# A change to a kernel

A Trainium2 kernel in raw Bass. Each change is traced through the code before it is run; then its result is given, and at the end why.

## The inputs

The reference program's inputs, by name, type and shape:

~~~text
L0_attn_hidden_states: float32 [8, 256, 256]
L0_attn_Wq: float32 [2048, 256]
L0_attn_Wk: float32 [2048, 256]
L0_attn_Wv: float32 [2048, 256]
L0_attn_Wg: float32 [2048, 256]
L0_attn_Wo: float32 [256, 2048]
L0_attn_Ws1: float32 [16, 256]
L0_attn_Ws2: float32 [1024, 16]
L0_attn_bs2: float32 [1024]
L0_attn_g_norm_weight: float32 [128]
L0_ffn_gate_W_packed: int32 [2048, 128]
L0_ffn_gate_scales: float32 [2048, 8]
L0_ffn_up_W_packed: int32 [2048, 128]
L0_ffn_up_scales: float32 [2048, 8]
L0_ffn_down_W_packed: int32 [256, 1024]
L0_ffn_down_scales: float32 [256, 64]
~~~

## The kernel

This version passes the check below. Parts that the changes do not touch are left out, as marked.

~~~python
from contextlib import ExitStack
import numpy as np
import concourse.bass as bass
from concourse import mybir
F32 = mybir.dt.float32
F32R = mybir.dt.float32r
F16 = mybir.dt.float16
I32 = mybir.dt.int32
ALU = mybir.AluOpType
ACT = mybir.ActivationFunctionType
AX_X = mybir.AxisListType.X
P = 128
B, T, D = 8, 256, 256
H, DK, DV, M = 16, 128, 128, 64
# ... lines 15 to 17 left out
BP = B // 2
TOK = 2 * T
KT = D // P
NT = TOK // P
NF = MLP // HP
EPS = 1e-5
CLAMP = 32.0
SCALE = DK ** -0.5
GELU_A, GELU_C = 0.044715, 0.7978845608028654
# ... lines 27 to 32 stand in the diff
        def sb(name, shape, dt=F32):
            return ctx.enter_context(nc.sbuf_tensor(name, shape, dt))
        def sem(name):
            return ctx.enter_context(nc.semaphore(name))
        acc = sb("acc", [P, BP * NT, D])
        xh = sb("xh", [P, KT, B * T], F32R)
        xl = sb("xl", [P, KT, B * T], F32R)
        wqk = [sb(f"wqk_{s}", [P, KT, 512], F32R) for s in ("hi", "lo")]
        wvg = [sb(f"wvg_{s}", [P, KT, 512], F32R) for s in ("hi", "lo")]
        wgu = [sb(f"wgu_{s}", [P, KT, 512], F32R) for s in ("hi", "lo")]
        wod = [sb(f"wod_{s}", [P, 4, D], F32R) for s in ("hi", "lo")]
        raw = sb("raw", [P, KT * 1024])
# ... lines 45 to 50 stand in the diff
        gn = sb("gn", [P, 1])
        rope = sb("rope", [P, 2, T])
        mask_a = sb("mask_a", [P, 2, P])
        mask_w = sb("mask_w", [P, 2, P])
        ident = sb("ident", [P, P])
        esT = [sb(f"esT{i}", [P, TOK]) for i in range(2)]
# ... lines 57 to 62 left out
        vS = [sb(f"vS{i}", [P, NT, 256]) for i in range(2)]
# ... lines 64 to 70 left out
        og = sb("og", [P, NT * 256])
        ogT = [[sb(f"ogT_{s}{h}", [P, TOK], F32R) for h in range(2)] for s in ("hi", "lo")]
        inter = [[sb(f"inter_{s}{e}", [P, TOK], F32R) for e in range(2)] for s in ("hi", "lo")]
# ... lines 74 to 87 left out
        bank = [ctx.enter_context(nc.psum_tensor(f"bank{i}", [P, 512], F32)) for i in range(8)]
        pj = bank[0:4]
        sc = bank[4:6]
        rg = bank[6:8]
        x_in = [sem(f"x_in{i}") for i in range(BP)]
        raw_in, packed_in, scaled_in, ws2_in = sem("raw_in"), sem("packed_in"), sem("scaled_in"), sem("ws2_in")
        ws1_in, const_in, out_sent = sem("ws1_in"), sem("const_in"), sem("out_sent")
        A_full, S_full, W_full, E_full = sem("A_full"), sem("S_full"), sem("W_full"), sem("E_full")
        ok_full, K_full, pT_full, o_full, ogT_full, out_full = (
            sem("ok_full"), sem("K_full"), sem("pT_full"), sem("o_full"), sem("ogT_full"), sem("out_full"))
        vg_full, qk_full, ffn_full = sem("vg_full"), sem("qk_full"), sem("ffn_full")
        xT_full, h1_full = sem("xT_full"), sem("h1_full")
        ws2_hi = sem("ws2_hi")
        scales_set, out_w, gn_half = sem("scales_set"), sem("out_w"), sem("gn_half")
        A_off, W_off, v_ready, gtanh, p_ready, osq_done = (
            sem("A_off"), sem("W_off"), sem("v_ready"), sem("gtanh"), sem("p_ready"), sem("osq_done"))
        ogT_hi, ff_sq, ff_tanh, inter_hi = sem("ogT_hi"), sem("ff_sq"), sem("ff_tanh"), sem("inter_hi")
        swapped, es_ready, J_ready, w_hi = sem("swapped"), sem("es_ready"), sem("J_ready"), sem("w_hi")
        xh_done, h1_done, ws1_hi = sem("xh_done"), sem("h1_done"), sem("ws1_hi")
        A_diag, W_diag, G_ready, okz_done, mx_done = (
            sem("A_diag"), sem("W_diag"), sem("G_ready"), sem("okz_done"), sem("mx_done"))
        rs_done, rs2_done, ms_done, msn_done, mse_done, scal_done = (
            sem("rs_done"), sem("rs2_done"), sem("ms_done"), sem("msn_done"),
            sem("mse_done"), sem("scal_done"))
        og_done, ogT_lo, acc_done, qe_ready = sem("og_done"), sem("ogT_lo"), sem("acc_done"), sem("qe_ready")
        ff_arg, ff_gelu, inter_done = sem("ff_arg"), sem("ff_gelu"), sem("inter_done")
        cos_done, sin_done, clip_done, scan_done, enz_ready = (
            sem("cos_done"), sem("sin_done"), sem("clip_done"), sem("scan_done"), sem("enz_ready"))
        code_step = sem("code_step")
        ws2_lo, h1_lo = sem("ws2_lo"), sem("h1_lo")
        bn_done, mv_done, var_done, xn_done, xl_done = (
            sem("bn_done"), sem("mv_done"), sem("var_done"), sem("xn_done"), sem("xl_done"))
# ... lines 120 to 125 stand in the diff
        raw_k = raw[:, :].rearrange("p (k n) -> p k n", k=KT)
# ... lines 127 to 135 stand in the diff
                eng.wait_ge(s, value)
        def tokens(bp, tile=None):
            return slice(bp * TOK, (bp + 1) * TOK) if tile is None else slice(
                bp * TOK + tile * P, bp * TOK + (tile + 1) * P)
        def each_stage(eng, stage):
            for hp in range(HP):
                for bp in range(BP):
                    stage(hp, bp, hp == bp == 0, hp == HP - 1 and bp == BP - 1)
        def three(pe, dst, stat, mov, start, stop):
            pe.matmul(dst, stat[0], mov[0], start=start, stop=False)
            pe.matmul(dst, stat[0], mov[1], start=False, stop=False)
            return pe.matmul(dst, stat[1], mov[0], start=False, stop=stop)
# ... lines 148 to 165 stand in the diff
                sp.dma_start(ws2_raw[:, :], w_slot[hp + 1]).then_inc(ws2_in, 16)
                sp.dma_start(raw[:, :], w_qkvg[hp + 1]).then_inc(raw_in, 16)
                sp.dma_start(packed[:, :], w_packed[hp + 1]).then_inc(packed_in, 16)
                sp.dma_start(scaled[:, :], w_scaled[hp + 1]).then_inc(scaled_in, 16)
            for bp in range(BP):
                sp.wait_ge(acc_done, 2 * ((HP - 1) * BP + bp + 1))
                sp.dma_start(out_rows[:, bp * NT:(bp + 1) * NT, :],
                             acc[:, bp * NT:(bp + 1) * NT, :]).then_inc(out_sent, 16)
            sp.wait_ge(out_sent, 16 * BP)
        @block.tensor
        def _(pe):
            def project_vg(n, bp, hp, i, free):
                if i == 0:
                    wait(pe, w_lo, 4 * hp + W_VG + 1)
                if free:
                    pe.wait_ge(ff_gelu if i % 2 == 0 else inter_done, 2 * (n - 1) + i // 2 + 1)
                for k in range(KT):
                    mm = three(pe, pj[i][:, :], [a[:, k, tokens(bp, i)] for a in xhl],
                               [w[:, k, :] for w in wvg], k == 0, k == KT - 1)
                mm.then_inc(vg_full, 1)
            def project_qk(n, bp, hp, i):
                if i == 0:
                    wait(pe, w_lo, 4 * hp + W_QK + 1)
                pe.wait_ge(G_ready, 4 * n + i + 1)
                for k in range(KT):
                    mm = three(pe, pj[i][:, :], [w[:, k, i * P:(i + 1) * P] for w in wqk],
                               [a[:, k, tokens(bp)] for a in xhl], k == 0, k == KT - 1)
                mm.then_inc(qk_full, 1)
            def mlp_up(st, bp, hp, i):
                if i == 0:
                    wait(pe, w_lo, 4 * hp + W_GU + 1)
                pe.wait_ge(cos_done, 4 * st + i + 1)
                col = (i % 2 * 2 + i // 2) * P
                for k in range(KT):
                    mm = three(pe, pj[i][:, :], [w[:, k, col:col + P] for w in wgu],
                               [a[:, k, tokens(bp)] for a in xhl], k == 0, k == KT - 1)
                mm.then_inc(ffn_full, 1)
# ... lines 203 to 209 stand in the diff
                    mm = pe.transpose(dst[:, i * P:(i + 1) * P], src[:, i * P:(i + 1) * P], ident[:, :])
                mm.then_inc(E_full, 1)
            def scores(st, bp, i, hp):
# ... lines 213 to 215 left out
                dst = sc[b]
# ... lines 217 to 221 left out
            def slot_reads(st):
                pe.wait_ge(A_off, 4 * st + 4)
                pe.wait_ge(J_ready, st + 1)
# ... lines 225 to 260 left out
            def gated_transpose(done):
                pe.wait_ge(og_done, 2 * done)
                for h in range(2):
                    for i in range(NT):
                        mm = pe.transpose(rg[h][:, i * P:(i + 1) * P],
                                          og[:, i * 256 + h * DV:i * 256 + (h + 1) * DV], ident[:, :])
                    mm.then_inc(ogT_full, 1)
            def outputs(done, b, hp, free_okz):
                if b == 0:
# ... lines 270 to 272 left out
                    wait(pe, w_lo, 4 * hp + W_OD + 1)
                elif free_okz is not None:
                    pe.wait_ge(okz_done, free_okz)
                for tt in range(2):
                    cols = slice((2 * b + tt) * P, (2 * b + tt + 1) * P)
                    for s in range(4):
                        src = ogT if s < 2 else inter
                        mm = three(pe, rg[1 - b][:, tt * D:(tt + 1) * D],
# ... lines 281 to 348 stand in the diff
                    pe.wait_ge(A_off, 4 * st + 3)
# ... lines 350 to 410 stand in the diff
            gated_transpose(STEPS)
            outputs(STEPS, 0, HP - 1, None)
            outputs(STEPS, 1, HP - 1, None)
        @block.scalar
        def _(act):
            def split_hi(hp, which):
                if which == W_VG:
                    wait(act, vg_full, 16 * hp)
                    act.wait_ge(raw_in, 16 * hp + 16)
                    dst, src = wvg[0][:, :, :], raw_k[:, :, 512:1024]
                elif which == W_QK:
                    wait(act, qk_full, 16 * hp)
                    act.wait_ge(raw_in, 16 * hp + 16)
                    dst, src = wqk[0][:, :, :], raw_k[:, :, 0:512]
                elif which == W_GU:
                    wait(act, ffn_full, 16 * hp)
                    act.wait_ge(mlp_w, 2 * hp + 2)
                    dst, src = wgu[0][:, :, :], mlp_raw
# ... lines 429 to 438 left out
            def prepare_out(hp):
                act.wait_ge(w_lo, 4 * hp + W_QK + 1)
                act.activation(od_raw[:, 0:512], scaled[:, 768:1280], ACT.Copy, scale=gn[:, 0:1]).then_inc(out_w, 1)
            def split_slot(hp):
                wait(act, S_full, BP * hp)
                act.wait_ge(ws2_in, 16 * hp + 16)
                act.activation(ws2[:, :], ws2_raw[:, :], ACT.Copy).then_inc(ws2_hi, 1)
# ... lines 446 to 457 left out
            def slot_exp(n, par):
                act.wait_ge(clip_done, n + 1)
                act.activation(esT[par][:, :], esT[par][:, :], ACT.Exp).then_inc(es_ready, 1)
            def copy_J(n, src):
                act.wait_ge(E_full, n + 1)
                wait(act, ok_full, n)
                act.activation(esJ[:, :, :].rearrange("p n m -> p (n m)"), src, ACT.Copy).then_inc(J_ready, 1)
# ... lines 465 to 473 left out
            def off_diagonal(diag, done, dst, st, i, scale):
                act.wait_ge(diag, 4 * st + i + 1)
                act.activation(dst[i][:, 1, :], sc[i % 2][:, P:2 * P], ACT.Copy,
                               scale=scale).then_inc(done, 1)
            def square_o(st, b):
                act.wait_ge(o_full, 2 * st + b + 1)
                wait(act, ms_done, 2 * st + b)
                act.activation(osq[:, :], rg[b][:, :], ACT.Square).then_inc(osq_done, 1)
            def gated_hi(done, h):
                act.wait_ge(ogT_full, 2 * (done - 1) + h + 1)
                wait(act, out_full, 2 * (done - 1))
                act.activation(ogT[0][h][:, :], rg[h][:, :], ACT.Copy).then_inc(ogT_hi, 1)
            def gate_square(st, e):
                act.wait_ge(ffn_full, 4 * st + 2 * e + 1)
                wait(act, inter_done, 2 * (st - 1) + e + 1)
                act.activation(ffa[e][:, :], pj[2 * e][:, :], ACT.Square,
                               scale=GELU_A ** 0.5).then_inc(ff_sq, 1)
            def gate_tanh(st, e):
                act.wait_ge(ff_arg, 2 * st + e + 1)
                act.activation(ffb[e][:, :], ffb[e][:, :], ACT.Tanh, scale=GELU_C).then_inc(ff_tanh, 1)
            def hidden_hi(st, e):
# ... lines 495 to 547 stand in the diff
                    split_hi(hp + 1, W_VG)
                off_diagonal(*a_args, 2, SCALE)
                off_diagonal(*a_args, 3, SCALE)
                gate_square(st, 1)
                if not first:
# ... lines 553 to 567 stand in the diff
                    prepare_out(hp + 1)
                softmax_exp(st)
                if not last:
                    copy_v(st + 1, npar, 2)
                    copy_v(st + 1, npar, 3)
                hidden_hi(st, 0)
# ... lines 574 to 579 stand in the diff
                off_diagonal(*w_args, 1, 1.0)
                if bp == 3 and more:
                    split_hi(hp + 1, W_GU)
                if bp == 2 and more:
# ... lines 584 to 597 stand in the diff
            gated_hi(STEPS, 0)
            gated_hi(STEPS, 1)
        @block.vector
        def _(dve):
            cos = rope[:, 0, :].unsqueeze(1).to_broadcast([P, 2, T])
            sin = rope[:, 1, :].unsqueeze(1).to_broadcast([P, 2, T])
            def two(ap):
                return ap.rearrange("p (b t) -> p b t", b=2)
            def diagonal(full, done, dst, st, i, mask, used):
                dve.wait_ge(full, 4 * st + i + 1)
                wait(dve, *used)
                src = sc[i % 2][:, 0:3 * P].rearrange("p (n t) -> p n t", n=3)
                dve.tensor_tensor(dst[i][:, 0:3:2, :], src[:, 0:3:2, :], mask[:, :, :], ALU.mult).then_inc(done, 1)
# ... lines 611 to 641 left out
            def clip(n, par, src):
                dve.wait_ge(S_full, n + 1)
                wait(dve, W_full, 4 * (n - 1))
                wait(dve, scan_done, 2 * (n - 1))
                dve.tensor_scalar(esT[par][:, :], src, CLAMP, -CLAMP, ALU.min, ALU.max).then_inc(clip_done, 1)
            def gate_g(n, par, i):
                dve.wait_ge(gtanh, 4 * n + i + 1)
                if i == 0:
                    wait(dve, og_done, 2 * (n - 1))
                dve.scalar_tensor_tensor(out=G[par][:, i * 256:(i + 1) * 256], in0=th[i % 2][:, :], scalar=1.0,
                                         in1=pj[i][:, 256:512], op0=ALU.add, op1=ALU.mult).then_inc(G_ready, 1)
            def cumulate(n, par):
                dve.wait_ge(es_ready, n + 1)
                wait(dve, qe_ready, n - 1)
                for b in range(2):
                    c = slice(b * T, (b + 1) * T)
                    dve.tensor_tensor_scan(enzT[par][:, c], esT[par][:, c], esT[par][:, c], 0.0,
                                           ALU.add, ALU.max).then_inc(scan_done, 1)
            def invert(n, par, b):
                dve.wait_ge(scan_done, 2 * n + b + 1)
                c = slice(b * T, (b + 1) * T)
                dve.reciprocal(enzT[par][:, c], enzT[par][:, c]).then_inc(enz_ready, 1)
# ... lines 664 to 690 left out
            def gate_gelu(st, e):
                dve.wait_ge(ff_tanh, 2 * st + e + 1)
                dve.scalar_tensor_tensor(out=ffa[e][:, :], in0=ffb[e][:, :], scalar=1.0, in1=pj[2 * e][:, :],
                                         op0=ALU.add, op1=ALU.mult).then_inc(ff_gelu, 1)
# ... lines 695 to 702 left out
            def rope_cos(n, i):
                dve.wait_ge(swapped, 4 * n + i + 1)
                wait(dve, roped, 4 * n + i - 1)
                dve.tensor_tensor(two(ra[i % 2][:, :]), two(pj[i][:, :]), cos, ALU.mult).then_inc(cos_done, 1)
            def rope_sin(n, i):
                dve.tensor_tensor(two(xs[i % 2][:, :]), two(xs[i % 2][:, :]), sin, ALU.mult).then_inc(sin_done, 1)
            def decode(hp, part):
                if part == 0:
                    dve.wait_ge(packed_in, 16 * hp + 16)
                    ins = dve.tensor_scalar(packed[:, :], packed[:, :], 0xFF, None, ALU.bitwise_and)
                else:
                    dve.wait_ge(code_step, 5 * hp + part)
# ... lines 715 to 717 left out
                if part == 2:
                    ins = dve.tensor_scalar(packed[:, :], codes[:, :], 9, 0x0E000E00, ALU.logical_shift_left,
                                            ALU.bitwise_and)
                if part == 3:
                    ins = dve.tensor_scalar(codes[:, :], codes[:, :], 12, -0x7FFF8000, ALU.logical_shift_left,
                                            ALU.bitwise_and)
# ... lines 724 to 730 stand in the diff
                for i in range(NT):
                    dve.bn_stats(bns[:, i, :], acc[:, bp * NT + i, :]).then_inc(bn_done, 1)
                for i in range(NT):
                    dve.wait_ge(bn_done, bp * NT + i + 1)
                    if i == 0 and bp:
                        dve.wait_ge(xpow_done, bp)
# ... lines 737 to 752 stand in the diff
                dve.tensor_tensor(ws2[rows, :], ws2_raw[rows, :], ws2[rows, :].bitcast(F32),
                                   ALU.subtract).then_inc(ws2_lo, 4)
            def inner_lo(bp, src):
# ... lines 756 to 784 stand in the diff
                more = hp < HP - 1
                a_args = (A_full, A_diag, At, st)
# ... lines 787 to 815 stand in the diff
                    clip(st + 1, npar, sc[0][:, :])
                if not first:
# ... lines 818 to 835 stand in the diff
                    decode(hp + 1, 2)
                if bp == 3 and more:
                    decode(hp + 1, 4)
                if not last:
                    invert(st + 1, npar, 1)
                    gate_g(st + 1, npar, 2)
                softmax_inverse(st)
                if not first:
                    add_share(st, pbp, 1)
# ... lines 845 to 874 stand in the diff
                if bp == 2 and more:
                    decode(hp + 1, 3)
# ... lines 877 to 887 left out
        def _(pool):
            def split_lo(hp, which):
                pool.wait_ge(w_hi, 4 * hp + which + 1)
                if which == W_VG:
                    dst, src, hi = wvg[1][:, :, :], raw_k[:, :, 512:1024], wvg[0][:, :, :]
                elif which == W_QK:
                    dst, src, hi = wqk[1][:, :, :], raw_k[:, :, 0:512], wqk[0][:, :, :]
                elif which == W_GU:
                    dst, src, hi = wgu[1][:, :, :], mlp_raw, wgu[0][:, :, :]
                else:
                    dst, src, hi = (wod[1][:, :, :].rearrange("p s c -> p (s c)"), od_raw,
                                    wod[0][:, :, :].rearrange("p s c -> p (s c)"))
                pool.tensor_tensor(dst, src, hi.bitcast(F32), ALU.subtract).then_inc(w_lo, 1)
            def dequantise(hp, which):
# ... lines 902 to 909 left out
                else:
                    for e in range(2):
                        pool.tensor_tensor(od_raw[:, 512 + e * D:512 + (e + 1) * D], halves[:, 512:768, e],
                                           scaled[:, 512:768], ALU.mult).then_inc(down_w, 1)
            def rotate(n, i):
                pool.wait_ge(cos_done, 4 * n + i + 1)
                pool.wait_ge(sin_done, 4 * n + i + 1)
                wait(pool, A_full, 4 * n)
                pool.tensor_tensor(qkT[:, i, :], ra[i % 2][:, :], xs[i % 2][:, :], ALU.add).then_inc(roped, 1)
            def norm_pow(done):
                pool.wait_ge(mse_done, done)
                wait(pool, scal_done, done - 1)
                pool.tensor_tensor(rstd[:, :], mse[:, :], mhalf[:, :], ALU.pow).then_inc(pow_done, 1)
            def hidden_lo(st, e):
# ... lines 924 to 939 stand in the diff
            ins.then_inc(consts, 1)
            def x_pow(bp):
                pool.wait_ge(var_done, bp + 1)
                if bp:
# ... lines 944 to 975 stand in the diff
                hidden_lo(st, 1)
                if not last:
                    for i in range(4):
                        rotate(st + 1, i)
# ... lines 980 to 983 left out
def lay_out(a):
# ... lines 985 to 994 left out
    packed = np.concatenate([units(a["L0_ffn_gate_W_packed"]), units(a["L0_ffn_up_W_packed"]), down], axis=2)
# ... lines 996 to 999 left out
    scaled = np.concatenate([gs, us, ds, wo], axis=2)
# ... lines 1001 to 1012 left out
    cos, sin = np.cos(ang).astype(np.float32), np.sin(ang).astype(np.float32)
    return np.ascontiguousarray(np.stack([np.concatenate([cos, cos]), np.concatenate([-sin, sin])], axis=1))
# ... lines 1015 to 1021 stand in the diff
            for n, a in arrays.items()]
    out = nc.dram_tensor("out_0", (B, T, D), F32, kind="ExternalOutput").ap()
# ... lines 1024 to 1026 left out
~~~

## The check

Each version is built for the chip and then run in the instruction-level simulator with its race detector on. The run must end, and the outputs must be finite and agree with the reference within bounds. A version can fail by a data race, a semaphore race, a deadlock, NaN or inf, wrong values, a read of memory that it has not written, or a refusal by the build. The simulator fills memory that was never written with NaN and refuses most reads of bytes that still belong to an earlier tile. The race detector takes semaphore waits and drains, with what follows from them, as order. Queue order serves between TensorE's matmuls and transposes, except in the row-tile case below; on another engine it does not order a compute instruction's write after an earlier compute instruction's read, whatever the distance. It also counts as data races, when nothing orders them, two engines on one PSUM bank and 32-partition quadrant, reads included; two matmuls from different row tiles of one tiling mode into one bank and quadrant; and two Pool instructions in which different Q7 cores both read or both write the same 16 partitions, the cores being counted from each operand's start partition. A wait on an engine's compute instruction covers its earlier compute instructions. Most reads of SBUF or PSUM bytes last written under another tensor's name are refused, padding included.

## Change 1, to the kernel above

~~~diff
--- before.py
+++ after.py
@@ -27,6 +27,7 @@
 STEPS = HP * BP
 GROUP = 32
 SLOT_K = 3 * GROUP
+WARM = 24
 W_VG, W_QK, W_GU, W_OD = range(4)
 def build(nc, x, w_qkvg, w_packed, w_scaled, w_slot, w_slot1, g_norm, rope_tab, out):
     with ExitStack() as ctx:
@@ -45,6 +46,8 @@
         packed = sb("packed", [P, 768], I32)
         codes = sb("codes", [P, 768], I32)
         scaled = sb("scaled", [P, 1280])
+        xb = sb("xb", [P, NT, D])
+        ws1_s = [sb(f"ws1_{s}", [P, KT, P], F32R) for s in ("hi", "lo")]
         ws2_raw = sb("ws2_raw", [SLOT_K, P])
         ws2 = sb("ws2", [SLOT_K, P], F32R)
         h1 = sb("h1", [SLOT_K, BP, TOK], F32R)
@@ -120,6 +123,7 @@
         mlp_w, down_w = sem("mlp_w"), sem("down_w")
         roped, inter_lo, pow_done, w_lo = (
             sem("roped"), sem("inter_lo"), sem("pow_done"), sem("w_lo"))
+        ident_set, raw0_in, vg0_hi, vg0_lo = sem("ident_set"), sem("raw0_in"), sem("vg0_hi"), sem("vg0_lo")
         const_set, consts, ws1_lo, xpow_done = sem("const_set"), sem("consts"), sem("ws1_lo"), sem("xpow_done")
         x_rows = x.rearrange("b (n p) d -> p (b n) d", p=P)
         out_rows = out.rearrange("b (n p) d -> p (b n) d", p=P)
@@ -127,9 +131,8 @@
         mlp_raw = raw[:, 0:1024].rearrange("p (k n) -> p k n", k=KT)
         od_raw = raw[:, 1024:2048]
         xn = [og[:, :].rearrange("p (n d) -> p n d", n=NT), G[1][:, :].rearrange("p (n d) -> p n d", n=NT),
-              vS[1][:, :, :], og[:, :].rearrange("p (n d) -> p n d", n=NT)]
+              xb[:, :, :], xb[:, :, :]]
         ws1 = osq[:, 0:KT * P].rearrange("p (k n) -> p k n", k=KT)
-        ws1_s = [ogT[s][0][:, 0:KT * P].rearrange("p (k n) -> p k n", k=KT) for s in range(2)]
         xhl = (xh, xl)
         def wait(eng, s, value):
             if not isinstance(value, int) or value > 0:
@@ -148,18 +151,22 @@
         block = ctx.enter_context(nc.Block())
         @block.sync
         def _(sp):
-            for bp in range(BP):
+            def load_x(bp):
                 sp.dma_start(acc[:, bp * NT:(bp + 1) * NT, :],
                              x_rows[:, bp * NT:(bp + 1) * NT, :]).then_inc(x_in[bp], 16)
-                if bp == 0:
-                    sp.dma_start(ws1, w_slot1).then_inc(ws1_in, 16)
-                    sp.dma_start(raw[:, :], w_qkvg[0]).then_inc(raw_in, 16)
-                    sp.dma_start(ws2_raw[:, :], w_slot[0]).then_inc(ws2_in, 16)
-                    sp.dma_start(rope[:, :, :], rope_tab).then_inc(const_in, 16)
-                    sp.dma_start(gn[:, :], g_norm).then_inc(const_in, 16)
-                if bp == 1:
-                    sp.dma_start(packed[:, :], w_packed[0]).then_inc(packed_in, 16)
-                    sp.dma_start(scaled[:, :], w_scaled[0]).then_inc(scaled_in, 16)
+            first = w_qkvg[0].rearrange("p (k n) -> p k n", k=KT)
+            load_x(0)
+            sp.dma_start(raw_k[:, :, 512:1024], first[:, :, 512:1024]).then_inc(raw0_in, 16)
+            sp.dma_start(raw_k[:, :, 0:512], first[:, :, 0:512]).then_inc(raw_in, 16)
+            sp.dma_start(ws1, w_slot1).then_inc(ws1_in, 16)
+            sp.dma_start(packed[:, :], w_packed[0]).then_inc(packed_in, 16)
+            sp.dma_start(ws2_raw[:, :], w_slot[0]).then_inc(ws2_in, 16)
+            sp.dma_start(scaled[:, :], w_scaled[0]).then_inc(scaled_in, 16)
+            load_x(1)
+            sp.dma_start(rope[:, :, :], rope_tab).then_inc(const_in, 16)
+            sp.dma_start(gn[:, :], g_norm).then_inc(const_in, 16)
+            load_x(2)
+            load_x(3)
             for hp in range(HP - 1):
                 sp.wait_ge(w_lo, 4 * hp + 4)
                 sp.wait_ge(ws2_lo, 4 * hp + 4)
@@ -203,7 +210,7 @@
             def slot_scores(n, bp, hp):
                 if bp == 0:
                     pe.wait_ge(ws2_lo, 4 * hp + 4)
-                pe.matmul(sc[0][:, :] if n is not None else sc[1][:, :],
+                pe.matmul(sc[0][:, :] if n is not None else rg[0][:, :],
                           ws2[:, :], h1[:, bp, :], start=True, stop=True).then_inc(S_full, 1)
             def slot_transpose(dst, src):
                 for i in range(NT):
@@ -281,68 +288,75 @@
                                    [src[u][s % 2][:, cols] for u in range(2)],
                                    [w[:, s, :] for w in wod], s == 0, s == 3)
                 mm.then_inc(out_full, 1)
-            def transpose_x(bp):
+            def transpose_x(bp, k, dst):
                 pe.wait_ge(xn_done, bp + 1)
-                for k in range(KT):
-                    if bp == 1:
-                        pe.wait_ge(xh_done, k + 1)
-                        pe.wait_ge(xl_done, k + 1)
-                    if bp == 2 and k == 0:
-                        pe.wait_ge(h1_done, 4)
-                        pe.wait_ge(h1_lo, 2)
-                    if bp == 2 and k == 1:
-                        pe.wait_ge(h1_done, 4)
-                        pe.wait_ge(h1_lo, 2)
-                    if bp == 3 and k == 0:
-                        pe.wait_ge(okz_done, 1)
-                    if bp == 3 and k == 1:
-                        pe.wait_ge(J_ready, 2)
-                    for i in range(NT):
-                        mm = pe.transpose(rg[k][:, i * P:(i + 1) * P], xn[bp][:, i, k::KT], ident[:, :])
-                    mm.then_inc(xT_full, 1)
+                for i in range(NT):
+                    mm = pe.transpose(dst[:, i * P:(i + 1) * P], xn[bp][:, i, k::KT], ident[:, :])
+                mm.then_inc(xT_full, 1)
+            def x_split(n):
+                pe.wait_ge(xh_done, n)
+                pe.wait_ge(xl_done, n)
             def slot_inner(bp, dst):
-                pe.wait_ge(xl_done, KT * (bp + 1))
-                pe.wait_ge(xh_done, KT * (bp + 1))
+                x_split(KT * (bp + 1))
                 for k in range(KT):
                     mm = three(pe, dst[:, :], [w[:, k, :] for w in ws1_s],
                                [a[:, k, tokens(bp)] for a in xhl], k == 0, k == KT - 1)
                 mm.then_inc(h1_full, 1)
-            pe.wait_ge(consts, 1)
-            transpose_x(0)
+            pe.wait_ge(ident_set, 1)
+            for i in range(WARM):
+                pe.matmul(pj[3][:, 0:P], ident[:, :], ident[:, :], start=True, stop=True)
+            for k in range(KT):
+                transpose_x(0, k, rg[k])
+            for i in range(NT):
+                for k in range(KT):
+                    if i == 0:
+                        x_split(k + 1)
+                        pe.wait_ge(w_lo if k else vg0_lo, 1)
+                    mm = three(pe, pj[i][:, :], [a[:, k, tokens(0, i)] for a in xhl],
+                               [w[:, k, :] for w in wvg], k == 0, k == KT - 1)
+                mm.then_inc(vg_full, 1)
             pe.wait_ge(ws1_lo, 1)
-            slot_inner(0, sc[0])
-            for i in range(NT):
-                if i == 3:
-                    pe.wait_ge(h1_lo, 1)
-                    pe.wait_ge(h1_done, 2)
-                    slot_scores(None, 0, 0)
-                project_vg(0, 0, 0, i, False)
-            transpose_x(1)
+            slot_inner(0, rg[0])
             project_qk(0, 0, 0, 0)
             project_qk(0, 0, 0, 1)
-            pe.wait_ge(es_ready, 1)
-            slot_transpose(sc[0], esT[0])
+            transpose_x(1, 0, rg[1])
             project_qk(0, 0, 0, 2)
-            slot_inner(1, rg[0])
             project_qk(0, 0, 0, 3)
             def stage(hp, bp, first, last):
                 st = 4 * hp + bp
                 nbp = (bp + 1) % BP
                 nhp = hp + 1 if bp == BP - 1 else hp
                 php = hp - 1 if bp == 0 else hp
+                prep = st + 2 if st < 2 else None
+                if first:
+                    mlp_up(st, bp, hp, 0)
+                    x_split(KT + 1)
+                    transpose_x(1, 1, rg[1])
+                    mlp_up(st, bp, hp, 1)
                 for i in (0, 1):
-                    if first:
-                        pe.wait_ge(clip_done if i == 1 else J_ready, 1)
-                    else:
+                    if not first:
                         pe.wait_ge(W_off, 4 * st - 1 + i)
                     scores(st, bp, i, hp)
-                mlp_up(st, bp, hp, 0)
-                mlp_up(st, bp, hp, 1)
+                if first:
+                    pe.wait_ge(h1_done, 2)
+                    pe.wait_ge(h1_lo, 1)
+                    slot_scores(None, 0, 0)
+                    mlp_up(st, bp, hp, 2)
+                    slot_inner(1, rg[1])
+                else:
+                    mlp_up(st, bp, hp, 0)
+                    mlp_up(st, bp, hp, 1)
                 for i in (2, 3):
                     pe.wait_ge(A_off, 4 * st + i - 1)
                     scores(st, bp, i, hp)
-                mlp_up(st, bp, hp, 2)
+                if not first:
+                    mlp_up(st, bp, hp, 2)
                 mlp_up(st, bp, hp, 3)
+                if first:
+                    pe.wait_ge(es_ready, 1)
+                    slot_transpose(rg[0], esT[0])
+                    pe.wait_ge(h1_done, 4)
+                    pe.wait_ge(h1_lo, 2)
                 if not first:
                     gated_transpose(st)
                 if not last:
@@ -350,61 +364,59 @@
                     slot_scores(st, nbp, nhp)
                 if not last:
                     project_vg(st + 1, nbp, nhp, 0, True)
-                if first:
-                    transpose_x(2)
                 if not last:
                     project_vg(st + 1, nbp, nhp, 1, True)
-                if first:
-                    slot_inner(2, rg[1])
-                else:
+                if not first:
                     pe.wait_ge(ogT_hi, 2 * st - 1)
                     pe.wait_ge(ogT_lo, 2 * st - 1)
                 slot_reads(st)
+                if prep:
+                    pe.wait_ge(clip_done, st + 2)
+                    transpose_x(prep, 0, sc[0])
                 if not first:
                     outputs(st, 0, php, None)
                 if not last:
                     project_vg(st + 1, nbp, nhp, 2, True)
                 slot_rows(st)
+                if prep:
+                    x_split(KT * prep + 1)
+                    transpose_x(prep, 1, sc[0])
                 if not first:
                     outputs(st, 1, php, st + 1)
                 if not last:
                     project_vg(st + 1, nbp, nhp, 3, True)
                 pe.wait_ge(p_ready, st + 1)
-                if first:
-                    pe.wait_ge(h1_done, 6)
-                    pe.wait_ge(h1_lo, 3)
-                else:
+                if not first:
                     pe.wait_ge(acc_done, 2 * st - 1)
                 for i in range(NT):
                     mm = pe.transpose(rg[1][:, i * P:(i + 1) * P], sm[:, i * P:(i + 1) * P], ident[:, :])
                 mm.then_inc(pT_full, 1)
                 if not last:
                     project_qk(st + 1, nbp, nhp, 0)
+                if prep:
+                    slot_inner(prep, sc[0])
+                if not last:
                     project_qk(st + 1, nbp, nhp, 1)
                 pe.wait_ge(qe_ready, st + 1)
                 if not last:
                     pe.wait_ge(es_ready, st + 2)
                     slot_transpose(rg[1], esT[nbp % 2])
                     pe.wait_ge(clip_done, st + 2)
+                if prep:
+                    pe.wait_ge(h1_done, 2 * prep + 2)
+                    pe.wait_ge(h1_lo, prep + 1)
                 slot_weights(st, bp, 0)
                 if not last:
                     project_qk(st + 1, nbp, nhp, 2)
-                if first:
-                    transpose_x(3)
                 pe.wait_ge(W_off, 4 * st + 2)
                 slot_weights(st, bp, 1)
                 if not last:
                     project_qk(st + 1, nbp, nhp, 3)
                 pe.wait_ge(v_ready, 4 * st + 4)
-                if first:
-                    slot_inner(3, rg[1])
-                else:
+                if not first:
                     pe.wait_ge(acc_done, 2 * st)
                 values(st, bp, 0)
-                if first:
-                    pe.wait_ge(h1_done, 8)
-                    pe.wait_ge(h1_lo, 4)
-                elif not last:
+                if not last:
                     pe.wait_ge(J_ready, st + 2)
                 values(st, bp, 1)
             each_stage(pe, stage)
@@ -495,53 +507,56 @@
                 act.wait_ge(inter_done, 2 * st + e + 1)
                 wait(act, out_full, 2 * st)
                 act.activation(inter[0][e][:, :], ffb[e][:, :], ACT.Copy).then_inc(inter_hi, 1)
-            def x_hi(bp):
-                for k in range(KT):
-                    act.wait_ge(xT_full, KT * bp + k + 1)
-                    act.activation(xh[:, k, tokens(bp)], rg[k][:, :], ACT.Copy).then_inc(xh_done, 1)
+            def x_hi(bp, k, src):
+                act.wait_ge(xT_full, KT * bp + k + 1)
+                act.activation(xh[:, k, tokens(bp)], src[:, :], ACT.Copy).then_inc(xh_done, 1)
             def inner_copy(bp, src):
                 act.wait_ge(h1_full, bp + 1)
                 for g in range(2):
                     rows = slice(g * GROUP, g * GROUP + RANK)
                     act.activation(h1[rows, bp, :], src[rows, :], ACT.Copy).then_inc(h1_done, 1)
+            act.wait_ge(raw0_in, 16)
+            act.activation(wvg[0][:, 0, :], raw_k[:, 0, 512:1024], ACT.Copy).then_inc(vg0_hi, 1)
+            act.activation(wvg[0][:, 1, :], raw_k[:, 1, 512:1024], ACT.Copy).then_inc(w_hi, 1)
+            x_hi(0, 0, rg[0])
+            x_hi(0, 1, rg[1])
+            split_hi(0, W_QK)
             act.wait_ge(ws1_in, 16)
             for k in range(KT):
                 ins = act.activation(ws1_s[0][:, k, :], ws1[:, k, :], ACT.Copy)
             ins.then_inc(ws1_hi, 1)
-            act.wait_ge(const_set, 4)
-            split_hi(0, W_VG)
-            x_hi(0)
-            split_slot(0)
-            inner_copy(0, sc[0])
-            split_hi(0, W_QK)
             prepare_scales(0)
             copy_v(0, 0, 0)
             copy_v(0, 0, 1)
+            split_slot(0)
             copy_v(0, 0, 2)
-            slot_exp(0, 0)
             copy_v(0, 0, 3)
-            act.wait_ge(const_in, 32)
-            act.activation(gn[:, :], gn[:, :], ACT.Copy, scale=0.5).then_inc(gn_half, 1)
-            act.wait_ge(gn_half, 1)
-            prepare_out(0)
-            x_hi(1)
+            split_hi(0, W_GU)
             swap_halves(0, 0)
+            act.wait_ge(const_set, 4)
+            inner_copy(0, rg[0])
             swap_halves(0, 1)
-            copy_J(0, sc[0][:, :])
-            split_hi(0, W_GU)
+            x_hi(1, 0, rg[1])
             swap_halves(0, 2)
-            inner_copy(1, rg[0])
             swap_halves(0, 3)
+            x_hi(1, 1, rg[1])
             def stage(hp, bp, first, last):
                 st = 4 * hp + bp
                 npar = (bp + 1) % 2
                 a_args = (A_diag, A_off, At, st)
                 w_args = (W_diag, W_off, Wt, st)
                 more = hp < HP - 1
+                prep = st + 2 if st < 2 else None
+                if first:
+                    gate_square(st, 0)
                 off_diagonal(*a_args, 0, SCALE)
                 off_diagonal(*a_args, 1, SCALE)
-                gate_square(st, 0)
+                if not first:
+                    gate_square(st, 0)
                 gate_tanh(st, 0)
+                if first:
+                    slot_exp(0, 0)
+                    inner_copy(1, rg[1])
                 if bp == 1:
                     split_hi(hp, W_OD)
                 if bp == 3 and more:
@@ -553,15 +568,20 @@
                     gated_hi(st, 0)
                     gated_hi(st, 1)
                 gate_tanh(st, 1)
+                if first:
+                    copy_J(0, rg[0][:, :])
                 if not last:
                     slot_exp(st + 1, npar)
-                if first:
-                    x_hi(2)
-                if not last:
                     copy_v(st + 1, npar, 0)
                     copy_v(st + 1, npar, 1)
                 if first:
-                    inner_copy(2, rg[1])
+                    act.wait_ge(const_in, 32)
+                    act.activation(gn[:, :], gn[:, :], ACT.Copy, scale=0.5).then_inc(gn_half, 1)
+                    act.wait_ge(gn_half, 1)
+                    prepare_out(0)
+                if prep:
+                    x_hi(prep, 0, sc[0])
+                    x_hi(prep, 1, sc[0])
                 if bp == 3 and more:
                     split_hi(hp + 1, W_QK)
                     prepare_scales(hp + 1)
@@ -574,6 +594,9 @@
                 hidden_hi(st, 1)
                 if not last:
                     swap_halves(st + 1, 0)
+                if prep:
+                    inner_copy(prep, sc[0])
+                if not last:
                     swap_halves(st + 1, 1)
                     copy_J(st + 1, rg[1][:, :])
                 off_diagonal(*w_args, 0, 1.0)
@@ -584,14 +607,10 @@
                     split_slot(hp + 1)
                 if not last:
                     swap_halves(st + 1, 2)
-                if first:
-                    x_hi(3)
                 off_diagonal(*w_args, 2, 1.0)
                 off_diagonal(*w_args, 3, 1.0)
                 if not last:
                     swap_halves(st + 1, 3)
-                if first:
-                    inner_copy(3, rg[1])
                 square_o(st, 0)
                 square_o(st, 1)
             each_stage(act, stage)
@@ -724,7 +743,7 @@
                 if part == 4:
                     ins = dve.tensor_tensor(packed[:, :], packed[:, :], codes[:, :], ALU.bitwise_or)
                 ins.then_inc(code_step, 1)
-            def normalise(bp):
+            def x_stats(bp):
                 dve.wait_ge(x_in[bp], 16)
                 wait(dve, mv_done, NT * bp)
                 wait(dve, xn_done, bp)
@@ -737,16 +756,18 @@
                     dve.bn_aggr(mv[:, i, :], bns[:, i, :]).then_inc(mv_done, 1)
                 dve.wait_ge(mv_done, (bp + 1) * NT)
                 dve.tensor_scalar(mse[:, 0:NT], mv[:, :, 1], EPS, None, ALU.add).then_inc(var_done, 1)
+            def x_scale(bp):
                 dve.wait_ge(xpow_done, bp + 1)
+                if bp == 3:
+                    dve.wait_ge(xT_full, KT * bp)
                 for i in range(NT):
                     ins = dve.tensor_scalar(xn[bp][:, i, :], acc[:, bp * NT + i, :], mv[:, i, 0:1],
                                             rstd[:, i:i + 1], ALU.subtract, ALU.mult)
                 ins.then_inc(xn_done, 1)
-            def x_lo(bp):
-                for k in range(KT):
-                    dve.wait_ge(xh_done, KT * bp + k + 1)
-                    dve.tensor_tensor(xl[:, k, tokens(bp)], rg[k][:, :], xh[:, k, tokens(bp)].bitcast(F32),
-                                      ALU.subtract).then_inc(xl_done, 1)
+            def x_lo(bp, k, src):
+                dve.wait_ge(xh_done, KT * bp + k + 1)
+                dve.tensor_tensor(xl[:, k, tokens(bp)], src[:, :], xh[:, k, tokens(bp)].bitcast(F32),
+                                  ALU.subtract).then_inc(xl_done, 1)
             def slot_lo(hp):
                 rows = slice(GROUP, 2 * GROUP)
                 dve.wait_ge(ws2_hi, hp + 1)
@@ -756,29 +777,29 @@
                 dve.wait_ge(h1_done, 2 * bp + 2)
                 dve.tensor_tensor(h1[2 * GROUP:2 * GROUP + RANK, bp, :], src[0:RANK, :],
                                   h1[0:RANK, bp, :].bitcast(F32), ALU.subtract).then_inc(h1_lo, 1)
-            normalise(0)
-            x_lo(0)
-            normalise(1)
+            x_stats(0)
+            x_scale(0)
+            x_lo(0, 0, rg[0])
+            x_lo(0, 1, rg[1])
+            for part in range(5):
+                decode(0, part)
             slot_lo(0)
-            inner_lo(0, sc[0])
-            gate_g(0, 0, 0)
-            decode(0, 0)
-            gate_g(0, 0, 1)
-            decode(0, 1)
-            gate_g(0, 0, 2)
-            clip(0, 0, sc[1][:, :])
-            decode(0, 2)
-            gate_g(0, 0, 3)
-            decode(0, 3)
-            decode(0, 4)
-            x_lo(1)
-            cumulate(0, 0)
+            for i in range(NT):
+                gate_g(0, 0, i)
+            x_stats(1)
             dve.wait_ge(const_in, 32)
-            for i in range(4):
-                rope_cos(0, i)
-                rope_sin(0, i)
-                if i == 2:
-                    inner_lo(1, rg[0])
+            rope_cos(0, 0)
+            rope_sin(0, 0)
+            x_scale(1)
+            rope_cos(0, 1)
+            rope_sin(0, 1)
+            inner_lo(0, rg[0])
+            x_lo(1, 0, rg[1])
+            rope_cos(0, 2)
+            rope_sin(0, 2)
+            x_lo(1, 1, rg[1])
+            rope_cos(0, 3)
+            rope_sin(0, 3)
             def stage(hp, bp, first, last):
                 st = 4 * hp + bp
                 par, npar, pbp = bp % 2, (bp + 1) % 2, (bp - 1) % BP
@@ -787,29 +808,33 @@
                 w_args = (W_full, W_diag, Wt, st)
                 if bp == 3 and more:
                     slot_lo(hp + 1)
+                prep = st + 2 if st < 2 else None
                 diagonal(*a_args, 0, mask_a, (ok_full, st))
                 if not first:
                     sum_squares(st - 1, 1)
                 diagonal(*a_args, 1, mask_a, (ok_full, st))
                 if first:
-                    invert(0, 0, 0)
+                    clip(0, 0, rg[0][:, :])
                 else:
                     norm_arg(st)
                 gate_arg(st, 0)
                 if first:
-                    invert(0, 0, 1)
-                if not first:
+                    gate_gelu(st, 0)
+                    inner_lo(1, rg[1])
+                else:
                     gate_scale(st)
                     gate_o(npar, 0)
                 diagonal(*a_args, 2, mask_a, (ok_full, st))
                 if not first:
                     gate_o(npar, 1)
-                gate_gelu(st, 0)
+                    gate_gelu(st, 0)
                 diagonal(*a_args, 3, mask_a, (ok_full, st))
                 hidden(st, 0)
                 if first:
-                    normalise(2)
+                    cumulate(0, 0)
                 gate_arg(st, 1)
+                if prep:
+                    x_stats(prep)
                 if not first:
                     gated_lo(st, 0)
                 if not last:
@@ -818,18 +843,27 @@
                     gated_lo(st, 1)
                 gate_gelu(st, 1)
                 hidden(st, 1)
-                if first:
-                    x_lo(2)
+                if prep:
+                    x_scale(prep)
                 if not last:
                     gate_g(st + 1, npar, 0)
-                    cumulate(st + 1, npar)
+                    if first:
+                        invert(0, 0, 0)
+                    else:
+                        cumulate(st + 1, npar)
                     gate_g(st + 1, npar, 1)
                 if first:
-                    inner_lo(2, rg[1])
+                    invert(0, 0, 1)
+                    cumulate(1, 1)
                 softmax_in(st, par)
-                if not last:
+                if prep:
+                    x_lo(prep, 0, sc[0])
+                if not last and not prep:
                     invert(st + 1, npar, 0)
                 softmax_max(st)
+                if prep:
+                    x_lo(prep, 1, sc[0])
+                    invert(st + 1, npar, 0)
                 if not first:
                     add_share(st, pbp, 0)
                 if bp == 2 and more:
@@ -845,30 +879,25 @@
                 if not last:
                     gate_g(st + 1, npar, 3)
                 slot_query(st, par)
-                if first:
-                    normalise(3)
                 if bp == 1 and more:
                     decode(hp + 1, 0)
                 if not last:
                     rope_cos(st + 1, 0)
                     rope_sin(st + 1, 0)
+                if prep:
+                    inner_lo(prep, sc[0])
                 diagonal(*w_args, 0, mask_w, (o_full, 2 * st))
                 diagonal(*w_args, 1, mask_w, (o_full, 2 * st))
                 if not last:
                     rope_cos(st + 1, 1)
                     rope_sin(st + 1, 1)
-                if first:
-                    x_lo(3)
+                diagonal(*w_args, 2, mask_w, (o_full, 2 * st))
+                diagonal(*w_args, 3, mask_w, (o_full, 2 * st))
                 if not last:
                     rope_cos(st + 1, 2)
                     rope_sin(st + 1, 2)
-                diagonal(*w_args, 2, mask_w, (o_full, 2 * st))
-                diagonal(*w_args, 3, mask_w, (o_full, 2 * st))
-                if not last:
                     rope_cos(st + 1, 3)
                     rope_sin(st + 1, 3)
-                if first:
-                    inner_lo(3, rg[1])
                 sum_squares(st, 0)
                 if bp == 1 and more:
                     decode(hp + 1, 1)
@@ -924,16 +953,17 @@
                 pool.wait_ge(inter_hi, 2 * st + e + 1)
                 pool.tensor_tensor(inter[1][e][:, :], ffb[e][:, :], inter[0][e][:, :].bitcast(F32),
                                    ALU.subtract).then_inc(inter_lo, 1)
+            pool.memset(ident[:, :], 0.0).then_inc(const_set, 1)
             pool.memset(mhalf[:, :], -0.5)
-            pool.memset(ident[:, :], 0.0)
             pool.memset(mask_a[:, :, :], SCALE).then_inc(const_set, 1)
-            pool.memset(mask_w[:, :, :], 1.0).then_inc(const_set, 1)
+            pool.memset(mask_w[:, :, :], 1.0)
+            pool.wait_ge(const_set, 1)
+            pool.affine_select(out=ident[:, :], in_=ident[:, :], compare_op=ALU.not_equal, fill=1.0, base=0,
+                               pattern=[[-1, P]], channel_multiplier=1).then_inc(ident_set, 1)
             pool.memset(h1[0:2 * GROUP, :, :].bitcast(F32), 1.0).then_inc(const_set, 1)
             pool.wait_ge(const_set, 3)
             pool.memset(h1[2 * GROUP:, :, :].bitcast(F32), 0.0).then_inc(const_set, 1)
             pool.wait_ge(const_set, 4)
-            pool.affine_select(out=ident[:, :], in_=ident[:, :], compare_op=ALU.not_equal, fill=1.0, base=0,
-                               pattern=[[-1, P]], channel_multiplier=1)
             for m in (mask_a, mask_w):
                 ins = pool.affine_select(out=m[:, :, :], in_=m[:, :, :], compare_op=ALU.is_ge, fill=0.0, base=0,
                                          pattern=[[0, 2], [1, P]], channel_multiplier=-1)
@@ -944,32 +974,32 @@
                     pool.wait_ge(xn_done, bp)
                 pool.tensor_tensor(rstd[:, 0:NT], mse[:, 0:NT], mhalf[:, 0:NT], ALU.pow).then_inc(xpow_done, 1)
             x_pow(0)
+            pool.wait_ge(xn_done, 1)
+            for k in range(KT):
+                pool.wait_ge(w_hi if k else vg0_hi, 1)
+                pool.tensor_tensor(wvg[1][:, k, :], raw_k[:, k, 512:1024], wvg[0][:, k, :].bitcast(F32),
+                                   ALU.subtract).then_inc(w_lo if k else vg0_lo, 1)
+            split_lo(0, W_QK)
             pool.wait_ge(ws1_hi, 1)
-            pool.tensor_tensor(ws1_s[1], ws1, ws1_s[0].bitcast(F32), ALU.subtract).then_inc(ws1_lo, 1)
-            split_lo(0, W_VG)
+            pool.tensor_tensor(ws1_s[1][:, :, :], ws1, ws1_s[0][:, :, :].bitcast(F32), ALU.subtract).then_inc(ws1_lo, 1)
+            dequantise(0, W_GU)
             x_pow(1)
-            split_lo(0, W_QK)
-            dequantise(0, W_GU)
-            rotate(0, 0)
-            rotate(0, 1)
             split_lo(0, W_GU)
-            rotate(0, 2)
-            rotate(0, 3)
+            for i in range(4):
+                rotate(0, i)
             def stage(hp, bp, first, last):
                 st = 4 * hp + bp
                 more = hp < HP - 1
-                if first:
-                    x_pow(2)
-                else:
+                if not first:
                     norm_pow(st)
+                if st < 2:
+                    x_pow(st + 2)
                 if bp == 1:
                     dequantise(hp, W_OD)
                     split_lo(hp, W_OD)
                 if bp == 3 and more:
                     split_lo(hp + 1, W_VG)
                     split_lo(hp + 1, W_QK)
-                if first:
-                    x_pow(3)
                 if bp == 3 and more:
                     dequantise(hp + 1, W_GU)
                 hidden_lo(st, 0)
@@ -1015,7 +1045,7 @@
 def kernel(**inputs):
     import concourse.bacc as _bacc
     from concourse.bass_utils import run_bass_kernel_spmd as _run
-    nc = _bacc.Bacc("TRN2", target_bir_lowering=False, num_devices=1)
+    nc = _bacc.Bacc("TRN2", target_bir_lowering=False, num_devices=1, dynamic_dma_scratch_size=1024)
     arrays = lay_out({n: np.asarray(a) for n, a in inputs.items()})
     arrays["rope_tab"] = rope_table()
     args = [nc.dram_tensor(f"in_{n}", a.shape, mybir.dt.from_np(a.dtype), kind="ExternalInput").ap()
~~~

### Trace

1. Hunks in order.
- WARM=24. New SBUF tensors `xb` [P,4,256] fp32 and `ws1_s` (two [P,2,128] F32R), which replace the views on `ogT`.
- Semaphores `ident_set, raw0_in, vg0_hi, vg0_lo` are added; `xn[2]`, `xn[3]` become `xb`.
- SP: the first QKVG load is split into `raw0_in` and `raw_in`; loads are reordered.
- PE: warm-up into `pj[3]`, per-k transposes, inner products on `rg`, `sc[0]`, and x tiles 2 and 3 prepared in steps 0 and 1 (`prep`).
- ACT, DVE and Pool preambles are reordered to match. The DMA scratch becomes 1024.

2. Space. `xb` adds 4096 bytes per partition and `ws1_s` adds 2*1024 = 2048, so 6144. Scratch of 1024 against the usual 16 KiB gives about 15 KiB back. The total cannot be formed from printed lines. All four DMA issuers printed are `sp`, which is HWDGE, so the SWDGE ring is not used by the printed loads.

3. Semaphore totals. `raw_in` gets 16 for hp 0, from the second half only; later `16*hp+16` still matches. Does anything read the V/G half on `raw_in` alone? `split_hi(0, W_VG)` is gone; ACT waits `raw0_in` 16. Pool's step reads `raw_k[:, k, 512:1024]` after `vg0_hi`/`w_hi`, which follow from it. `w_hi` for hp 0: the k=1 activation gives 1, `split_hi(0,W_QK)` 2, W_GU 3, W_OD 4. `w_lo`: k=1 gives 1, W_QK 2, W_GU 3, W_OD 4 in step bp 1. PE's k=1 wait on `w_lo` 1 fits; `vg0_lo` covers k=0. The next `raw` load waits `w_lo` 4.

4. `const_set`: ident memset 1, mask_a 2, h1 upper 3, h1 lower 4. The wait at 1 sits after the mask_a memset, which could raise the count to 1 or 2; Pool increments are in queue order and one engine's completions stand for earlier ones. Could the wait at 1 be met by mask_a first? "A wait on an engine's compute instruction covers its earlier compute instructions", so it is closed. The wait at 3 precedes `h1[2*GROUP:]`, covering `h1[0:64]`; the wait at 4 covers `mask_w`. The h1 memset follows the ident select on other bytes; Pool cores write by start partition: ident starts at 0 and h1 at 0. `h1[64:]` starts at 64, preceded by the wait at 3. The ident select can run beside the mask_a, mask_w or h1 memsets, which share the same partition-to-core mapping from start 0.

5. Warm-up. PE waits `ident_set`, then writes `pj[3][:,0:128]` 24 times, all on one engine. ident is a F32 tile, legal for matmul as for transpose. `pj[3]` is later started afresh by the vg projection with start=True. Nobody reads it between.

6. `xn[0]` is og and `xn[1]` is G[1]. `x_scale(1)` writes G[1]; `gate_g(1,1,0)` later writes G[1] in stage 0 after `hidden(0,1)`. PE reads G[1] in `transpose_x(1,1)`, before `mlp_up(0,1)`. DVE has waited `ffn_full` through `gate_arg`/`gate_gelu`, for example ffn 3 through ACT's gate_square(0,1) and gate_tanh, so that read is covered. og: next written in step 1's `gate_o`, long after `xT_full` 2.

7. `xT_full` order on PE: (0,0),(0,1),(1,0),(1,1),(2,0),(2,1),(3,0),(3,1), so counts 1 to 8; `x_hi(bp,k)` waits 2bp+k+1. Matches. `x_scale(3)` waits `xT_full` 6 before rewriting `xb`, which covers both transposes of x 2.

8. `rg` in the preamble. rg[0] and rg[1] take x0; `slot_inner(0, rg[0])` runs after PE's `x_split(2)` , so ACT and DVE have finished reading. `transpose_x(1,0,rg[1])` follows the same wait. Then `transpose_x(1,1,rg[1])` follows `x_split(3)`, covering `xh` and `xl` of (1,0). `slot_scores(None)` rewrites rg[0] after `h1_done` 2 and `h1_lo` 1. `slot_inner(1, rg[1])` waits x_split(4). `slot_transpose(rg[0], esT[0])` follows `es_ready` 1, which follows `clip_done` 1, the reader of rg[0].

9. Does the preamble deadlock? ACT's preamble ends with `x_hi(1,1)`, needing PE `transpose_x(1,1)`, which follows `mlp_up(0,0)` and x_split(3). `mlp_up(0,0)` waits `cos_done` 1 and w_lo 3: ACT's `split_hi(0,W_GU)` precedes. `x_split(3)` needs ACT x_hi(1,0), queued after swaps 0 and 1, and DVE x_lo(1,0) after `rope_cos(0,1)` and `inner_lo(0)`. project_qk 0..3 wait G_ready 1..4, produced earlier by DVE after `slot_lo(0)`, which needs `ws2_hi` from ACT's split_slot. ACT there runs copy_v(0,0,0..1) first, waiting on vg projections only. `rope_cos(0,2)` waits `swapped` 3 and `roped` 1; Pool rotates 0 after split_lo GU.

10. Pool's order: dequantise(0,W_GU) before x_pow(1). DVE: decode parts, slot_lo, gates, `x_stats(1)`, rope 0, x_scale(1) waiting `xpow_done` 2. dequantise needs decode, done earlier. Pool's split_lo(0,W_GU) needs `w_hi` 3, from ACT after copy_v. Closed without a cycle. `mlp_up(0,1)` needs cos_done 2, before.

11. Stage 0: `scores(0,0)`, `scores(0,1)`, then `slot_scores(None)`; A_full and `diagonal` read sc[0], sc[1]. `mlp_up(0,2)` waits cos_done 3; DVE's x_lo(1,1) and ropes 2, 3 lead into the diagonals, all independent of scores. rope 3 waits `roped` 2 and swapped 4. DVE: diagonal 0, 1, clip(0) waits S_full 1; gate_arg(0,0), whose lines are left out, presumably on gate_square and through it ffn; gate_gelu(0,0) waits ff_tanh 1, ACT before slot_exp. `inner_lo(1)` waits h1_done 4, ACT's `inner_copy(1)` after `slot_exp(0,0)`, which waits clip_done 1. h1_full 2 needs `slot_inner(1)` after mlp_up(0,2). But does `pj` column order matter: gate_arg reads pj[0] and gate pair pj[2] for e=1, ready at ffn 3.

12. ACT's first `gate_square(0,0)` waits ffn_full 1, issued before scores, so no wait backwards. PE scores 2 waits `A_off` 1: ACT off_diagonal 0 precedes gate_tanh. Runs.

13. The x 2 and x 3 path. In stage 0, `prep` = 2; in stage 1, 3; from step 2 it is None. `slot_scores` fills sc[0] after A_off 4st+3; PE waits clip_done st+2 before `transpose_x(prep,0,sc[0])`. The k=1 transpose waits x_split 5 or 7, equal to `x_lo(prep,0)`'s count; `slot_inner` waits 6 or 8; `slot_weights` is held by h1_done 6 or 8 and h1_lo 3 or 4. ACT reads sc[0] first, DVE after `xh_done`/`h1_done`, so the two engines never meet. Whether `slot_reads` or `slot_rows` writes sc[0] lies in left-out lines; the A_off 4st+4 wait points to sc[1].

14. Cycle in step 1? Pool blocks on `x_pow(3)` (var_done 4) before `split_lo(0,W_OD)`, which PE's `outputs(1,0)` needs. DVE's `x_stats(3)` follows gate_scale, hidden(1,0) and gate_arg(1,1), none of which printed lines tie to `outputs(1)`. norm_pow(1) precedes x_pow(3). `x_lo(prep,1)` needs x_hi, which needs x_split from the earlier `x_lo(prep,0)`. No cycle.

15. Shared `mse` and `rstd`. x_stats(3) writes mse after DVE's gate_scale, whose normal supply is norm_pow(1). `x_pow(3)` writes rstd after var_done 4, behind gate_scale's read on DVE. norm_pow(2) waits mse_done 2, behind x_scale(3). The `mv` reuse is held by `wait(dve, xn_done, bp)`.

16. Removed waits. `pe.wait_ge(consts,1)` is gone: who orders the masks before `diagonal`? Pool issues the selects before x_pow(0), and DVE waits xpow_done 1, which covers them. The h1 fill reaches PE through ACT's const_set 4 and `h1_done`. The old J_ready/clip_done waits before scores protected sc[0]/sc[1], which the preamble no longer uses.

17. `mlp_raw` overlaps the k=0 half of `raw`, V/G included. `dequantise(0,W_GU)` still follows both Pool splits; its waits are left out. `prepare_out` waits w_lo 2, covering the k=1 readers. `ws1` in osq is read by Pool before ws1_lo, which leads through PE to o_full before `square_o`.

18. Weighing. No certain fault appears in the printed lines. The riskiest new access is the reuse of sc[0] for x 2 and x 3, closed by `pe.wait_ge(clip_done, st + 2)` before and `pe.wait_ge(h1_lo, prep + 1)` after. Remaining doubt: left-out banks and waits, and the space total. The forecast is a pass.

Verdict before the run: it passes the check (chance of passing: 75 in 100).

### Result

The version deadlocked.

~~~text
DeadlockException: Deadlock detected!
simulate(): machine quiescent with 10 timeline(s) still parked — deadlock:
  Core 0: DVE waits for ACT, ACT waits for PL, PL waits for DVE.
  Core 0: DVE is stuck at I-10708 (EventSemaphore, just before kernel.py:708): ff_sq (Sem137) is 3 and must be >= 4. ACT I-7475 (Activation, kernel.py:501) would add 1, but comes 4 instructions after I-7468, where ACT is stuck; 60 more instructions would add to it.
  Core 0: ACT is stuck at I-7468 (Activation, kernel.py:446): down_w (Sem179) is 0 and must be >= 2. PL I-14913 (TensorTensor, kernel.py:941) would add 1, but comes 3 instructions after I-14909, where PL is stuck; 15 more instructions would add to it.
  Core 0: PL is stuck at I-14909 (EventSemaphore, just before kernel.py:975): var_done (Sem175) is 3 and must be >= 4. DVE I-10727 (TensorScalarPtr, kernel.py:758) would add 1, but comes 12 instructions after I-10708, where DVE is stuck.
  Core 0: SP is stuck at I-65 (EventSemaphore, just before kernel.py:173): w_lo (Sem183) is 3 and must be >= 4. PL I-14916 (TensorTensor, kernel.py:929) would add 1, but comes 5 instructions after I-14909, where PL is stuck; 28 more instructions would add to it.
  Core 0: PE
~~~

## Trying a fix

The message shows a ring in step 1. DVE wants `ff_sq` 4, the count of `gate_square(1, 1)`. ACT issues that only after `split_hi(0, W_OD)`, where it stands on `down_w` 2. Pool raises `down_w` twice in `dequantise(0, W_OD)`, but stands before it in `x_pow(3)`, on `var_done` 4. DVE gives that count in `x_stats(3)`, queued behind `gate_arg(1, 1)`, which wants `ff_sq` 4. SP's wait for `w_lo` 4 only follows; the PE line is cut. Change 1 set this off by putting `x_pow(st + 2)` in front of the `bp == 1` block. A repair can let Pool finish the O/down weights before it waits for x 3. Moving `x_pow` below that block does so and leaves the DVE order and `mse` reuse alone. Step 0 has no such block, so its order stays.

~~~diff
--- before.py
+++ after.py
@@ -993,9 +993,9 @@
                 if not first:
                     norm_pow(st)
-                if st < 2:
-                    x_pow(st + 2)
                 if bp == 1:
                     dequantise(hp, W_OD)
                     split_lo(hp, W_OD)
+                if st < 2:
+                    x_pow(st + 2)
                 if bp == 3 and more:
                     split_lo(hp + 1, W_VG)
~~~

Pool now raises `down_w` 2 without `var_done` 4; ACT splits the weights and reaches `gate_square(1, 1)`, DVE passes `gate_arg(1, 1)` and gives `var_done` 4. `x_pow(3)` still follows `norm_pow(1)` and precedes `norm_pow(2)`, so `rstd` keeps its order, and no count changes. The remaining risk is a fault hidden behind the deadlock: the x 3 path on `sc[0]` in step 1, or a later race resting on left-out waits. A pass is likelier than not. Chance of passing: 82 in 100.

The patched version passed the check.

The pass confirms that the order on Pool was the fault; the patched version was not run on a chip. The patch cures it. `x_pow(3)` now stands behind `dequantise(0, W_OD)` and `split_lo(0, W_OD)`, and with them behind ACT's weight split. Moving `x_stats(prep)` in front of `gate_arg(st, 1)` on DVE would be another place to mend; no run tested it.

## Why change 1 failed

The rule comes from the code and the message: an in-order queue blocked on a wait cannot reach the later instruction that would satisfy it. Before the change, `x_pow(3)` and `normalise(3)` both ran in step 0, ahead of `dequantise(0, W_OD)` and the W_OD splits in step 1. A chip would likely hang too (not run): the Trainium skill's pages on PSUM and TensorE give these three engines strict FIFO queues, and its hang guide names unsatisfiable semaphore waits as a usual cause.

The trace in hindsight. Step 14 reached the right place. It asked whether Pool blocks on `x_pow(3)` before the W_OD work, then tested only PE's `outputs(1)`: "none of which printed lines tie to `outputs(1)`". ACT, the other consumer of the W_OD work, was not followed.

Printed lines showed most of the chain; the waits on `down_w` in `split_hi` and on `ff_sq` in `gate_arg` are in left-out lines and had to be inferred. `dequantise` writes `od_raw` with `down_w`, and `split_lo` shows `od_raw` as the W_OD source, so ACT's `split_hi(hp, W_OD)` had to be expected to wait for it. The stage bodies of ACT and DVE print the rest of the order. "No cycle" was therefore false, and step 18 inherited it.

Step 12 traced ACT only for step 0, where the bp 1 branch is absent. Step 2's "four DMA issuers" is also wrong: the printed loads have one issuer, `sp`.

To carry over. When a wait is moved to another step or ahead of a conditional block on an in-order queue, list every engine that consumes what that block produces. Follow each queue to the increment the wait needs, in the very step where the condition is true.
